# A change to a kernel

A Trainium2 kernel in raw Bass. Each change is traced through the code before it is run; then its result is given, and at the end why.

## The inputs

The reference program's inputs, by name, type and shape:

~~~text
x: float32 [4, 512, 512]
itok_BxS_13_99985: int32 [4, 512]
ctx_2048: float32 [4, 512, 512]
mask_BxS2_ik0: int32 [4, 512]
L0_attn_q_w: float32 [512, 512]
L0_attn_k_w: float32 [512, 512]
L0_attn_v_w: float32 [512, 512]
L0_attn_q_b: float32 [512]
L0_attn_k_b: float32 [512]
L0_attn_v_b: float32 [512]
L0_attn_out_w: float32 [512, 512]
L0_attn_out_b: float32 [512]
L0_ffn_w1: float32 [2048, 512]
L0_ffn_b1: float32 [2048]
L0_ffn_w2: float32 [512, 2048]
L0_ffn_b2: float32 [512]
L1_attn_w_qkv: float32 [1536, 512]
L1_attn_b_qkv: float32 [1536]
L1_attn_w_out: float32 [512, 512]
L1_attn_b_out: float32 [512]
L1_xattn_Wq: float32 [512, 512]
L1_xattn_bq: float32 [512]
L1_xattn_Wk: float32 [512, 512]
L1_xattn_bk: float32 [512]
L1_xattn_Wv: float32 [512, 512]
L1_xattn_bv: float32 [512]
L1_xattn_Wo: float32 [512, 512]
L1_xattn_bo: float32 [512]
L1_xattn_ln_gamma: float32 [512]
L1_xattn_ln_beta: float32 [512]
L1_xattn_residual_scale: float32 []
L1_ffn_weight: float32 [512, 512]
L1_ffn_weight_scale: float32 []
L1_ffn_bias: float32 [512]
~~~

## The kernel

This version passes the check below. Parts that the changes do not touch are left out, as marked.

~~~python
from contextlib import ExitStack
import math
import concourse.bass as bass
from concourse import mybir
P = 128
NB = 4
S = 512
D = 512
NH = 16
HD = D // NH
T = S // P
C = D // P
# ... lines 13 to 16 left out
WSCALE = 64.0
# ... lines 18 to 20 left out
SIGN_PART = D * INNER // P // SIGN_PARTS
NSLOT = NB * T + NE - 1
# ... lines 23 to 29 left out
AX = mybir.AxisListType
# ... lines 31 to 34 left out
RMAX = bass.bass_isa.ReduceOp.max
# ... lines 36 to 43 left out
        self.at, self.sem, self.per, self.base, self.n = phase.at, sem, per, b * per, 0
# ... lines 45 to 51 left out
class Machine:
    def __init__(self, nc, ctx, io):
        self.nc, self.ctx, self.io = nc, ctx, io
        sb = lambda name, shape, dt: ctx.enter_context(nc.sbuf_tensor(name, shape, dt))
        self.x = sb("x", [P, NB * T, D], F32)
        self.xn = sb("xn", [P, T, D], F32)
        self.xt = sb("xt", [P, 2, C, S], F16)
        self.w = sb("w", [P, 4, 2, C, D], F16)
        self.raw = sb("raw", [P, 2, C, D], F32)
        self.arena = sb("arena", [P, ARENA], F32)
        matrix = lambda a: a.rearrange("p (c o) -> p c o", c=C)
        self.tails = [matrix(self.arena[:, ARENA - (k + 1) * C * D:ARENA - k * C * D]) for k in (1, 0)]
        self.signs = self.arena[:, ARENA - C * INNER:].bitcast(F16)
        self.abs_sums = sb("abs_sums", [P, 2 * SIGN_PARTS], F32)
        self.turned = self.xt[:].rearrange("p a c t -> p (a c t)").bitcast(F32).rearrange("p (c o) -> p c o", c=C)
        self.raws = [self.raw[:, 0], self.raw[:, 1]]
        self.ident = sb("ident", [P, P], F32)
        self.ident16 = sb("ident16", [P, P], F16)
        self.place = sb("place", [P, NB * T], I32)
        self.slot_expert = sb("slot_expert", [P, NSLOT], I32)
        self.mhalf = sb("mhalf", [P, T], F32)
        self.carrier = sb("carrier", [P, 1], F32)
        self.eps = sb("eps", [P, T], F32)
        self.stats = sb("stats", [P, T, 6], F32)
# ... lines 76 to 82 stand in the diff
        self.sems, self.count, self.first = {}, {}, {}
        self.used = 0
# ... lines 85 to 96 left out
    def take(self, n, dt=F32):
        words = (n + 1) // 2 if dt == F16 else n
        a = self.arena[:, self.used:self.used + words]
        self.used += words
        assert self.used <= ARENA, self.used
        return a if dt == F32 else a.bitcast(dt)
    def take_back(self, g, b, tiles=None):
        for t in range(b * T, (b + 1) * T) if tiles is None else [b * T + k for k in tiles]:
            g.indirect_dma_start(self.x[:, t, :], None, self.io["sorted_y"][:, :], bass.IndirectOffsetOnAxis(self.place[:, t:t + 1], 0),
                                 compute_op=ALU.add).then_inc(self.gathered[b] if b else self.gathered_first[t], 16)
# ... lines 107 to 114 left out
def slot(ap, i):
    return ap[:, bass.ds(i, 1), :].rearrange("p a n -> p (a n)")
class Norm:
    def __init__(self, m, name, calls):
        self.m = m
        self.sums = m.sem(f"{name}_bn_sums", calls * T)
        self.moments = m.sem(f"{name}_moments", calls * T)
        self.rstd_ready = m.sem(f"{name}_rstd_ready", calls)
        self.eps_added = m.sem(f"{name}_eps_added", calls)
        self.xn_ready = m.sem(f"{name}_xn_ready", calls * T)
        self.at = counter(m.start)
    def dve_stats(self, v, src, tiles):
        for i in tiles:
            v.bn_stats(self.m.stats[:, i, :], src(i)).then_inc(self.sums, 1)
# ... lines 129 to 147 left out
    def pool(self, g, b):
        m = self.m
        g.wait_ge(*self.at(self.moments, b * T + T))
        g.tensor_tensor(m.rstd[:], m.mv[:, :, 1:2].rearrange("p t a -> p (t a)"), m.eps[:],
                        ALU.add).then_inc(self.eps_added, 1)
        g.wait_ge(*self.at(self.eps_added, b + 1))
        g.tensor_tensor(m.rstd[:], m.rstd[:], m.mhalf[:], ALU.pow).then_inc(self.rstd_ready, 1)
class Phase:
    def __init__(self, m, name):
        self.m, self.name = m, name
        self.following = None
        self.at = counter(m.next_phase())
        self.io = m.io
# ... lines 161 to 166 left out
    def sp_following(self, sp):
        if self.following:
            self.following.sp_early(sp)
# ... lines 170 to 175 left out
    def act_early(self, act): pass
    def dve(self, v): pass
    def pool(self, g): pass
    def sp(self, sp): pass
class Start(Phase):
    def __init__(self, m):
        super().__init__(m, "start")
        s, take = self.sem, m.take
        self.x_loaded, self.const = self.sems("x_loaded", 2, 16), s("const_loaded", 16 * 4)
# ... lines 185 to 189 left out
        self.own, self.total, self.before, self.rank = (e_t(take(n)) for _ in range(4))
# ... lines 191 to 198 left out
    def sp(self, sp):
        m, io = self.m, self.io
# ... lines 201 to 210 left out
    def pool(self, g):
        g.memset(self.m.mhalf[:], -0.5).then_inc(self.consts, 1)
        g.memset(self.m.eps[:], EPS).then_inc(self.consts, 1)
        g.wait_ge(*self.at(self.consts, 2))
        self.norm.pool(g, 0)
# ... lines 216 to 248 left out
        last = slice(NB * T - 1, NB * T)
# ... lines 250 to 279 left out
        self.m, self.at, self.mats, self.bufs, self.early = phase.m, phase.at, mats, bufs, early
        n = len(mats)
        self.loaded = [phase.sem(f"weight_loaded{k}", 16) for k in range(n)]
        self.high_done, self.low_done = phase.sem("weight_high", n), phase.sem("weight_low", n - by_pool)
# ... lines 284 to 308 left out
    def pool(self, g, n):
        g.wait_ge(*self.at(self.scaled, n + 1))
        g.tensor_tensor(flat(self.m.w[:, n, 1]), flat(self.buf(n)), flat(self.m.w[:, n, 0]), ALU.subtract).then_inc(self.pool_low_done, 1)
# ... lines 312 to 328 left out
class Attention(Phase):
    NPROJ = 2 * C
    def __init__(self, m, name, mats, bufs, early, q_bias, k_bias, v_bias, out_bias, rope=False, cross=False):
        super().__init__(m, name)
        self.weights = Weights(self, mats, bufs, early, 0 if rope else 3 if cross else 2, 0 if rope else 2)
        self.rope, self.cross = rope, cross
        self.biases = (k_bias, q_bias)
        self.v_bias, self.out_bias = v_bias, out_bias
        take = m.take
# ... lines 338 to 348 left out
        self.ctxn, self.sums, self.inverse = take(S), take(S), take(NQ)
        self.ob = take(D)
        self.vrows, self.pick = take(D, F16), take(P, F16)
# ... lines 352 to 356 left out
        if cross:
            self.cth = m.raw[:, 1].rearrange("p c o -> p (c o)").bitcast(F16).rearrange("p (a c t) -> p a c t", a=2, c=C)
# ... lines 359 to 368 stand in the diff
        if rope:
            self.place_now, self.pool_carrier = take(T, I32), take(1)
# ... lines 371 to 373 left out
        self.vb, self.vhigh = self.pt[:, 1, 0:D], self.pt[:, 1, D:2 * D].bitcast(F16)[:, 0:D]
# ... lines 375 to 378 left out
        if cross:
            self.delta = take(T * D).rearrange("p (t d) -> p t d", t=T)
# ... lines 381 to 424 left out
        self.x_done = s("x_done", cross * NB * T)
        self.nconst = 16 * (4 + 3 * rope + 4 * cross)
        self.nconsts = 6 if cross else 2
        self.const, self.consts_done = s("const_loaded", self.nconst), s("consts_done", self.nconsts)
    def wait_free(self, eng, item, b):
        k, before = self.place[item][0], self.ahead.get(item, (None,))
# ... lines 431 to 434 left out
    def wait_full(self, eng, item, b):
        k, u = self.place[item]
        eng.wait_ge(*self.at(self.bank_full[k], b * self.uses + u + 1))
# ... lines 438 to 463 left out
    def make_plan(self, first):
# ... lines 465 to 483 left out
        for n, (place, kinds) in enumerate(places):
            for kind in kinds:
                item = (kind, count[kind])
                slot = count["p"] % 2 if kind == "p" and n < lead else 0
# ... lines 488 to 508 left out
    def sp(self, sp):
        m, io = self.m, self.io
        row = lambda a: a.rearrange("(a n) -> a n", a=1).broadcast_to([P, D])
# ... lines 512 to 514 left out
        if self.rope:
            loads += [(self.cos, io["rope_cos"]), (self.sin, io["rope_sin"]), (self.rot, io["rope_rot"])]
        if self.cross:
            loads += [(self.gamma, row(io["L1_xattn_ln_gamma"])), (self.beta, row(io["L1_xattn_ln_beta"])),
                      (self.rs, io["L1_xattn_residual_scale"].rearrange("(a n) -> a n", a=1).broadcast_to([P, 1])),
                      (self.mask, io["mask_cols"])]
        for dst, src in loads:
            sp.dma_start(dst, src).then_inc(self.const, 16)
        self.weights.sp_rest(sp)
        if self.rope:
# ... lines 525 to 554 stand in the diff
                sp.wait_ge(*self.at(self.fl, b * self.NPROJ + 4 * half + (2 * (n + 1) if self.cross else n + 3)))
                for r, part in enumerate(parts):
                    for j in range(HG):
                        sp.dma_start(stack[HD * r:HD * (r + 1)].rearrange("p (c j) t -> p c j t", j=HG)[:, 2 * half:2 * half + 2, j, :],
                                     self.qf[HD * j:HD * (j + 1), w, part, 2 * half:2 * half + 2]).then_inc(self.stacked[half], 16)
# ... lines 560 to 565 stand in the diff
                     self.mt[0:HG * T, g % 2, :]).then_inc(self.mdma[g % 2], 16)
    def sp_early(self, sp):
        self.weights.sp_early(sp)
        if self.cross:
            sp.dma_start(self.m.raw[:, 0], self.io["ctxT"][0:D, :].rearrange("(c p) o -> p c o", p=P)).then_inc(self.audio_loaded, 16)
# ... lines 571 to 586 left out
    def pe_turn_max(self, pe, g, b):
# ... lines 588 to 593 left out
        pe.transpose(self.slot_banks(item, b)[0:HG * T, 0, 0:P], self.mx[:, g % 2].rearrange("p h t -> p (h t)"),
                     self.m.ident[:]).then_inc(self.slot_full[0], 1)
# ... lines 596 to 812 left out
    def act_audio(self, act, n, c):
        act.wait_ge(*self.at(self.audio_loaded, n * 16 + 16))
        act.activation(self.cth[:, 0, c], self.m.raw[:, 0, c], ACT.Copy, scale=WSCALE).then_inc(self.audio_high, 1)
    def dve_audio(self, v, n):
        v.wait_ge(*self.at(self.audio_high, n * C + C))
        v.scalar_tensor_tensor(out=flat(self.cth[:, 1]), in0=flat(self.m.raw[:, 0]), scalar=WSCALE, in1=flat(self.cth[:, 0]),
                               op0=ALU.mult, op1=ALU.subtract).then_inc(self.audio_low, 1)
    def vscale(self):
        return WSCALE * WSCALE if self.cross else WSCALE
    def act_value_bias(self, act):
        act.activation(self.vrows[0:HD, :], self.vb[0:HD, :], ACT.Copy, scale=self.vscale()).then_inc(self.bias_highs, 1)
        act.activation(self.vhigh[HD:2 * HD, :], self.vb[HD:2 * HD, :], ACT.Copy, scale=self.vscale()).then_inc(self.bias_highs, 1)
    def dve_value_bias(self, v):
        v.wait_ge(*self.at(self.bias_highs, 2))
        v.scalar_tensor_tensor(out=self.vrows[HD:2 * HD, :], in0=self.vb[HD:2 * HD, :], scalar=self.vscale(),
                               in1=self.vhigh[HD:2 * HD, :], op0=ALU.mult, op1=ALU.subtract).then_inc(self.bias_low, 1)
    def act_values(self, act, i, b):
        item = ("v", i)
        self.wait_full(act, item, b)
        act.activation(self.v[:, i, :], self.bank(item), ACT.Copy, scale=1.0 / self.vscale()).then_inc(self.bank_free[self.place[item][0]], 1)
    def act_context(self, act, g, b):
        act.wait_ge(*self.at(self.pv_done, b * NH + T * (g + 1)))
        act.wait_ge(*self.at(self.cl, b * C + g))
        act.activation(self.ctxn, self.m.ps[:, 6, :], ACT.Copy).then_inc(self.ctx_free, 1)
    def act_context_high(self, act, g, b):
        act.wait_ge(*self.at(self.normed, b * C + g + 1))
        act.activation(self.ct[:, 0, g, :], self.ctxn, ACT.Copy).then_inc(self.ch, 1)
    def act(self, act):
        descale = 1.0 / WSCALE
# ... lines 842 to 844 left out
        for n in range(self.weights.ahead, 4):
            self.weights.act(act, n)
# ... lines 847 to 862 stand in the diff
            act.wait_ge(*self.at(self.out_full, NB * T))
# ... lines 864 to 870 stand in the diff
            item = ("proj", n)
            w, c = self.proj_of(n)
# ... lines 873 to 879 left out
            s = descale if w or not self.cross else descale / WSCALE
            if n < 2 and not self.cross and not isinstance(b, int):
                act.wait_ge(*self.at(self.out_added, (b - 1) * T))
            act.activation(self.qb[:, n % 2, :], self.bank(item), ACT.Identity, scale=s,
                           bias=self.pb[:, C * w + c:C * w + c + 1]).then_inc(self.bank_free[self.place[item][0]], 1)
            if not self.rope:
                self.wait_read(act, item, b)
                self.act_wait_chunks(act, n, b)
                act.activation(self.qf[:, w, 0, c, :], self.qb[:, n % 2, :], ACT.Copy).then_inc(self.fh, 1)
# ... lines 889 to 899 left out
        for u in range(NH):
            g, kb = divmod(u, T)
            for h in range(2):
                act.wait_ge(*self.at(self.st_full[h], b * NH + u + 1))
                if self.cross:
                    act.wait_ge(*self.at(self.pv_done, b * NH + max(u - 1, 0)))
                else:
                    self.act_wait_block(act, u, h, b)
                act.activation(self.p(u)[:, 2 * h * S:(2 * h + 2) * S], flat(self.m.ps[:, 2 * h:2 * h + 2, :]),
                               ACT.Exp, scale=SOFTMAX_SCALE).then_inc(self.exp_done[h], 1)
            if kb == 0 and g and self.cross:
                self.act_context(act, g - 1, b)
            if kb == T - 1 and g:
                self.act_context_high(act, g - 1, b)
            for kind, n in self.planned(u, 3):
# ... lines 915 to 921 stand in the diff
            act.wait_ge(*self.at(self.out_added, b * T + i - 1))
        else:
            act.wait_ge(*self.at(self.t1_ready if self.rope else self.fl, (b + 2) * self.NPROJ))
        act.activation(self.qb[:, i % 2, :], self.bank(("out", i)), ACT.Copy, scale=1.0 / WSCALE).then_inc(self.out_free, 1)
    def act_wait_block(self, act, u, h, b):
        before = u - 3
# ... lines 928 to 930 left out
        if before >= 0:
            act.wait_ge(*self.at(self.values_done, b * NH + before + 1))
# ... lines 933 to 948 left out
    def dve_pair(self, v, p, b):
# ... lines 950 to 952 left out
        v.tensor_reduce(self.mx[:, g % 2, j:j + 2, t:t + 1].rearrange("p h t -> p (h t)"), self.slot_banks(item, b),
                        AX.X, ALU.max).then_inc(self.slot_free[self.slots[item][0]], 1)
# ... lines 955 to 974 left out
    def dve_read_sums(self, v, g, b):
# ... lines 976 to 980 left out
        v.transpose(self.sums, self.m.ps[:, 7, :]).then_inc(self.sums_read, 1)
    def dve_reciprocals(self, v, g, b):
        v.wait_ge(*self.at(self.sums_read, b * C + g + 1))
        one = self.inverse.rearrange("p (n k) -> p n k", k=1)
        v.reciprocal(one, blocked(self.sums)[:, :, 0:1]).then_inc(self.reciprocals, 1)
        v.wait_ge(*self.at(self.reciprocals, b * C + g + 1))
        v.transpose(blocked(self.sums), one.broadcast_to([P, NQ, HD])).then_inc(self.inverted, 1)
# ... lines 988 to 990 left out
    def dve_multiply(self, v, g, b):
# ... lines 992 to 994 left out
        v.tensor_tensor(self.ctxn, self.context(g), self.sums, ALU.mult).then_inc(self.normed, 1)
    def dve_last_low(self, v, b):
        g = C - 1
        v.wait_ge(*self.at(self.ch, b * C + C))
        v.tensor_tensor(self.ct[:, 1, g, :], self.ctxn, self.ct[:, 0, g, :], ALU.subtract).then_inc(self.cl, 1)
    def dve(self, v):
# ... lines 1001 to 1008 left out
        if self.cross:
            v.wait_ge(*self.at(self.const, n))
            v.wait_ge(*self.at(self.consts_done, 1))
            v.tensor_scalar(self.hi, self.mask, 0.5, CLIP_HIGH - CLIP_LOW, ALU.is_gt, ALU.mult).then_inc(self.consts_done, 1)
            v.tensor_scalar(self.rs, self.rs, 0.0, 0.3, ALU.max, ALU.min).then_inc(self.consts_done, 1)
            v.wait_ge(*self.at(self.consts_done, 3))
            v.tensor_scalar(self.hi, self.hi, CLIP_LOW, None, ALU.add).then_inc(self.consts_done, 1)
            v.tensor_scalar(self.rs64, self.rs, 1.0 / WSCALE, None, ALU.mult).then_inc(self.consts_done, 1)
            v.tensor_scalar(self.ob, self.ob, self.rs, None, ALU.mult).then_inc(self.consts_done, 1)
# ... lines 1018 to 1025 stand in the diff
            self.dve_batch(v, b)
        self.dve_context(v, C - 1, NB - 1)
        self.dve_last_low(v, NB - 1)
        for i in range(T):
            self.dve_out(v, i, NB - 1)
        if self.rope:
            self.dve_final_moments(v, NB - 1)
            self.dve_final_apply(v, NB - 1)
            for n in range(NE):
# ... lines 1035 to 1046 stand in the diff
            v.scalar_tensor_tensor(out=self.delta[:, i, :], in0=self.bank(item), scalar=self.rs64, in1=self.ob,
# ... lines 1048 to 1054 stand in the diff
        v.wait_ge(*self.at(self.bias_added, b * T + i + 1))
        v.scalar_tensor_tensor(out=xs, in0=self.bank(("out", i)), scalar=1.0 / WSCALE, in1=xs,
                               op0=ALU.mult, op1=ALU.add).then_inc(self.out_added, 1)
    def dve_final_moments(self, v, b):
        v.wait_ge(*self.at(self.out_added, b * T + T))
        v.wait_ge(*self.at(self.sent, b))
        v.tensor_copy(self.place_now, self.m.place[:, bass.ds(b * T, T)]).then_inc(self.place_ready, 1)
        self.ynorm.dve_moments(v, b, lambda i: slot(self.m.x, b * T + i))
    def dve_final_apply(self, v, b):
        self.ynorm.dve_apply(v, b, lambda i: slot(self.m.x, b * T + i), lambda i: self.normed_tokens(b)[:, i, :])
# ... lines 1065 to 1086 left out
    def dve_add(self, v, n, b):
# ... lines 1088 to 1091 left out
        for h in range(2):
            cols = slice(2 * h * S, (2 * h + 2) * S)
            v.wait_ge(*self.at(self.exp_done[h], b * NH + 2 * n + 2))
            v.tensor_tensor(self.pair_sum[:, cols], self.p(2 * n)[:, cols], self.p(2 * n + 1)[:, cols], ALU.add).then_inc(self.paired, 1)
    def dve_self_heads(self, v, b):
        m = self.m
        first = isinstance(b, int)
        nb = (b + 1) % NB
        own = lambda i: slot(m.x, nb * T + i)
        for u in range(NH):
# ... lines 1102 to 1123 left out
            for i in range(T):
                if u == (6, 6, 8, 8)[i] if self.rope else u == (4, 4, 6, 6)[i]:
                    self.norm.dve_apply(v, b, own, lambda i: m.xn[:, i, :], [i])
    def dve_rotate(self, v, n, b):
        item = ("rot", n)
        self.wait_full(v, item, b)
# ... lines 1130 to 1136 stand in the diff
        for i in range(T):
            d = self.delta[:, i, :]
            v.scalar_tensor_tensor(out=d, in0=d, scalar=m.mv[:, i, 0:1], in1=self.gamma,
                                   op0=ALU.subtract, op1=ALU.mult).then_inc(self.scaled, 1)
# ... lines 1141 to 1146 stand in the diff
                                   op0=ALU.mult, op1=ALU.add).then_inc(self.x_done, 1)
        v.wait_ge(*self.at(self.x_done, b * T + T))
        v.memset(m.carrier[:], 0.0)
        final = lambda i: slot(m.x, b * T + i)
        self.ynorm.dve_moments(v, b, final)
        self.ynorm.dve_apply(v, b, final, lambda i: m.xn[:, i, :])
        v.tensor_copy(m.final_mean[:, bass.ds(b * T, T)], m.mv[:, :, 0:1].rearrange("p t a -> p (t a)")).then_inc(self.kept, 1)
        v.tensor_copy(m.final_rstd[:, bass.ds(b * T, T)], m.rstd[:]).then_inc(self.kept, 1)
# ... lines 1155 to 1160 stand in the diff
            if g and kb == 1:
                self.dve_read_sums(v, g - 1, b)
                self.dve_reciprocals(v, g - 1, b)
            for h in range(2):
                p = self.p(u)[:, 2 * h * S:(2 * h + 2) * S]
                v.wait_ge(*self.at(self.exp_done[h], b * NH + u + 1))
# ... lines 1167 to 1170 left out
    def pool_context(self, g, c, b):
        g.wait_ge(*self.at(self.inverted, b * C + c + 1))
        g.wait_ge(*self.at(self.ctx_free, b * (C - 1) + c + 1))
        g.tensor_tensor(self.ctxn, self.ctxn, self.sums, ALU.mult).then_inc(self.normed, 1)
        self.pool_context_low(g, c, b)
    def pool_context_low(self, g, c, b):
        g.wait_ge(*self.at(self.ch, b * C + c + 1))
        g.tensor_tensor(self.ct[:, 1, c, :], self.ctxn, self.ct[:, 0, c, :], ALU.subtract).then_inc(self.cl, 1)
    def pool(self, g):
        m = self.m
        g.memset(self.pick[0:2 * HD, :], 0.0).then_inc(self.pick_made, 1)
        g.wait_ge(*self.at(self.pick_made, 1))
        for k in range(2):
            g.memset(self.pick[k * HD:k * HD + 1, :], 1.0).then_inc(self.pick_made, 1)
        g.wait_ge(*self.at(self.pick_made, 3))
        if self.rope:
            g.wait_ge(*self.at(self.const, self.nconst))
        if self.cross:
            self.pool_cross(g)
            return
        self.pool_self(g, 0, True)
        with g.Fori(1, NB) as b:
            self.pool_self(g, b, False)
        if self.rope:
            self.ynorm.pool(g, NB - 1)
            self.pool_scatter(g, NB - 1)
            g.wait_ge(self.scattered, NB * (16 * T))
        else:
            self.following.pool_ahead(g)
    def pool_self(self, g, b, first):
# ... lines 1201 to 1213 left out
        if not first:
            for i in range(T):
                xs = slot(m.x, (b - 1) * T + i)
# ... lines 1217 to 1242 left out
    def pool_scatter(self, g, b):
        m = self.m
        g.wait_ge(*self.at(self.ynorm.xn_ready, b * T + T))
# ... lines 1246 to 1251 left out
    def pool_bias(self, g, bias, b):
        g.wait_ge(*self.at(self.norm.xn_ready, b * T))
        for i in range(T):
            xs = slot(self.m.x, b * T + i)
            g.tensor_tensor(xs, xs, bias, ALU.add).then_inc(self.bias_added, 1)
    def pool_cross(self, g):
# ... lines 1258 to 1260 left out
        def batch(b, last):
            for n in range(half, self.NPROJ):
                self.pool_low(g, n, b)
            self.norm.pool(g, b)
            g.wait_ge(*self.at(self.const, self.nconst))
# ... lines 1266 to 1272 stand in the diff
                for n in range(1, half):
                    self.pool_low(g, n, b + 1)
            self.ynorm.pool(g, b)
        with g.Fori(0, NB - 1) as b:
            batch(b, False)
        batch(NB - 1, True)
    def pool_low(self, g, n, b):
# ... lines 1280 to 1282 left out
        g.tensor_tensor(self.qf[:, w, 1, c, :], src[:, n % 2, :], self.qf[:, w, 0, c, :],
                        ALU.subtract).then_inc(self.fl, 1)
# ... lines 1285 to 1288 left out
def flat(ap):
    return ap.rearrange("p a b -> p (a b)")
class Experts(Phase):
# ... lines 1292 to 1295 left out
        take = m.take
        self.positive, self.junk = take(SIGN_PART), take(SIGN_PART)
        pair = lambda dt=F32: take(2 * D, dt).rearrange("p (n d) -> p n d", n=2)
        self.xs, self.gate, self.a, self.ys = pair(), pair(), pair(), pair()
# ... lines 1300 to 1315 left out
        peeled, last = 4, NSLOT // 2 * 2
# ... lines 1317 to 1341 left out
    def dve_part(self, v, r, j):
        raw = flat(self.m.raw[:, j])[:, 0:SIGN_PART]
# ... lines 1344 to 1369 left out
        at = self.m.slot_expert[0:1, s:s + 1] if isinstance(s, int) else self.m.slot_expert[0:1, bass.ds(s, 1)]
        return pe.value_load(at, min_val=0, max_val=NE - 1)
# ... lines 1372 to 1442 left out
    def pool(self, g):
        m = self.m
        for k in range(2):
            g.wait_ge(*self.at(self.slot_stored[k], 16 * ((NSLOT + 1 - k) // 2)))
class BitMlp(Phase):
# ... lines 1448 to 1450 left out
        take = m.take
# ... lines 1452 to 1458 left out
        self.ms, self.am, self.r, self.top, self.inv, self.f, self.alpha = (take(2 * T) for _ in range(7))
# ... lines 1460 to 1466 left out
        self.const = s("const_loaded", 32)
# ... lines 1468 to 1486 left out
    def sp(self, sp):
        io, m = self.io, self.m
        row = lambda a, n: a.rearrange("(a n) -> a n", a=1).broadcast_to([P, n])
# ... lines 1490 to 1565 left out
        return act.activation(out, turned, ACT.Identity, bias=self.neghalf)
# ... lines 1567 to 1611 left out
    def row_factors(self, v, ch, cols, dim, which, r, alpha, done=None):
# ... lines 1613 to 1621 left out
        last = v.scalar_tensor_tensor(out=self.f[:, c], in0=self.inv[:, c], scalar=127.0 * d, in1=r, op0=ALU.mult, op1=ALU.mult)
# ... lines 1623 to 1661 left out
    def dve_step(self, v, b, i, has, first=False, last=False):
# ... lines 1663 to 1688 left out
        if has(4):
# ... lines 1690 to 1692 left out
            xs = slot(m.x, (b - 1) * T + i)
# ... lines 1694 to 1732 left out
    def pool_step(self, g, b, i, has, first=False, last=False):
# ... lines 1734 to 1738 left out
        if has(0):
# ... lines 1740 to 1744 left out
            xs = slot(m.x, b * T + i)
            g.tensor_tensor(xs, xs, self.b2, ALU.add).then_inc(self.bias_added, 1)
# ... lines 1747 to 1750 left out
    def pool(self, g):
        m = self.m
        g.memset(self.averager, -1.0 / (INNER * D)).then_inc(self.consts, 1)
        g.memset(self.magic, MAGIC_HALF).then_inc(self.consts, 1)
        g.memset(self.neghalf, -HALF).then_inc(self.consts, 1)
        m.take_back(g, 0, (0, 1))
        for i in range(T):
            g.wait_ge(*self.at(self.first_power, i + 1))
            g.tensor_tensor(self.roots[:, i, :], self.squares[:, i, :], m.mhalf[:, 0:2], ALU.pow).then_inc(self.first_powered, 1)
            if i < 2:
                m.take_back(g, 0, (2 + i,))
            else:
                m.take_back(g, 1, (2 * i - 4, 2 * i - 3))
        g.wait_ge(*self.at(self.const, 32))
        g.wait_ge(*self.at(self.first_factors, T))
        self.steps(self.pool_step, g)
        self.following.pool_ahead(g)
class Fp8Linear(Phase):
    FLOOR = 1.5 * 2.0 ** 14
    def __init__(self, m, name):
        super().__init__(m, name)
# ... lines 1772 to 1786 stand in the diff
        self.y_full, self.y_free = s("y_full0", NB * T), s("y_free0", NB * T)
        self.stored = s("stored", 16 * NB * T)
# ... lines 1789 to 1810 stand in the diff
        pe.wait_ge(*self.at(self.q_done, tile + 1))
        if tile >= T:
            pe.wait_ge(*self.at(self.bank_free, tile - T + 1))
        for c in range(C):
            last = pe.transpose(m.ps[:, i, 0:256].bitcast(F16)[:, c * P:(c + 1) * P], self.q[:, i, c * P:(c + 1) * P], m.ident16[:])
        last.then_inc(self.bank_full, 1)
    def pe_tile(self, pe, tile):
# ... lines 1818 to 1821 left out
        pe.matmul(m.ps[:, 4 + i, :], self.pick[0:96, :], self.bias_parts[0:96, :], start=True, stop=False)
        for c in range(C):
            for a in range(2):
                last = pe.matmul(m.ps[:, 4 + i, :], m.xt[:, b % 2, c, i * P:(i + 1) * P], m.w[:, 0, a, c, :],
# ... lines 1826 to 1831 stand in the diff
        pe.wait_ge(*self.at(self.bias_part, 6))
        pe.wait_ge(*self.at(self.pick_made, 4))
# ... lines 1834 to 1837 left out
    def act_value(self, act, tile):
# ... lines 1839 to 1841 left out
        act.activation(self.val[:, i, :], self.m.x[:, tile, :], ACT.Identity, scale=self.factor[:, tile:tile + 1],
                       bias=self.shift[:, tile:tile + 1]).then_inc(self.val_done, 1)
        act.wait_ge(*self.at(self.val_done, tile + 1))
        act.activation(self.size[:, i, :], self.val[:, i, :], ACT.Abs, scale=2.0 ** 20).then_inc(self.size_done, 1)
    def act_turned(self, act, tile):
        m, (b, i) = self.m, divmod(tile, T)
        act.wait_ge(*self.at(self.bank_full, tile + 1))
        if b >= 2:
# ... lines 1850 to 1856 stand in the diff
            self.act_turned(act, tile)
            if tile + T < NB * T:
                self.act_value(act, tile + T)
    def dve_round(self, v, tiles):
        val, size = (lambda i: self.val[:, i % T, :]), (lambda i: self.size[:, i % T, :])
        for i in tiles:
            v.wait_ge(*self.at(self.size_done, i + 1))
            v.scalar_tensor_tensor(out=val(i), in0=size(i), scalar=self.FLOOR, in1=val(i), op0=ALU.max, op1=ALU.add).then_inc(self.summed, 1)
        for i in tiles:
# ... lines 1866 to 1868 left out
            v.scalar_tensor_tensor(out=self.q[:, i % T, :], in0=size(i), scalar=self.FLOOR, in1=val(i), op0=ALU.max,
                                   op1=ALU.subtract).then_inc(self.q_done, 1)
    def dve_sum(self, v, tile):
        v.wait_ge(*self.at(self.y_full, tile + 1))
        xs = self.m.x[:, tile, :]
        v.scalar_tensor_tensor(out=xs, in0=self.m.ps[:, 4 + tile % T, :], scalar=1.0 / WSCALE, in1=xs,
                               op0=ALU.mult, op1=ALU.add).then_inc(self.y_free, 1)
# ... lines 1876 to 1891 stand in the diff
            self.dve_round(v, [i])
        for tile in range(0, NB * T, 2):
            if tile + T < NB * T:
# ... lines 1895 to 1909 stand in the diff
        g.tensor_scalar(self.bias[0:64, :], self.bias[0:64, :], WSCALE, None, ALU.mult).then_inc(self.bias_part, 1)
        for k in (1, 2):
            g.wait_ge(*self.at(self.bias_part, 2 * k))
            rest = self.bias[0:96 - 32 * k, :]
            g.tensor_tensor(rest, rest, part(k), ALU.subtract).then_inc(self.bias_part, 1)
            g.wait_ge(*self.at(self.bias_part, 2 * k + 1))
            g.tensor_copy(part(k), rest).then_inc(self.bias_part, 1)
def program(nc, io, stages):
    with ExitStack() as ctx:
        m = Machine(nc, ctx, io)
        phases = stages(m, io)
        for ph, following in zip(phases, phases[1:]):
# ... lines 1922 to 2004 left out
def kernel(**inputs):
# ... lines 2006 to 2010 left out
    io = {k: nc.dram_tensor(f"in_{k}", v.shape, _mybir.dt.from_np(v.dtype), kind="ExternalInput").ap() for k, v in arrays.items()}
    for name in ("sorted_x", "sorted_y"):
        io[name] = nc.dram_tensor(name, (NSLOT * P, D), F32, kind="Internal").ap()
    io["out"] = nc.dram_tensor("out", (NB, S, D), F32, kind="ExternalOutput").ap()
# ... lines 2015 to 2017 left out
~~~

## The check

Each version is built for the chip and then run in the instruction-level simulator with its race detector on. The run must end, and the outputs must be finite and agree with the reference within bounds. A version can fail by a data race, a semaphore race, a deadlock, NaN or inf, wrong values, a read of memory that it has not written, or a refusal by the build. The simulator fills memory that was never written with NaN and refuses most reads of bytes that still belong to an earlier tile.

## Change 1, to the kernel above

~~~diff
--- before.py
+++ after.py
@@ -76,7 +76,7 @@
         self.mv = sb("mv", [P, T, 2], F32)
         self.rstd = sb("rstd", [P, T], F32)
         self.final_mean, self.final_rstd = sb("final_mean", [P, NB * T], F32), sb("final_rstd", [P, NB * T], F32)
-        self.final_peak = sb("final_peak", [P, NB], F32)
+        self.final_peak = sb("final_peak", [P, NB - 1 + T], F32)
         self.fp8_scale = sb("fp8_scale", [P, 2], F32)
         self.ps = ctx.enter_context(nc.psum_tensor("ps", [P, 8, 512], F32))
         self.phase_end = ctx.enter_context(nc.semaphore("phase_end"))
@@ -359,10 +359,10 @@
             self.gamma, self.beta = take(D), take(D)
             self.rs, self.rs64 = take(1), take(1)
             self.mask, self.hi = take(NB * T, I32), take(NB * T)
-            self.audio_loaded, self.audio_high, self.audio_low = s("audio_loaded", 16 * (NB + 1)), s("audio_high", C * (NB + 1)), s("audio_low", NB + 1)
+            self.audio_loaded, self.audio_high, self.audio_low = s("audio_loaded", 16 * NB), s("audio_high", C * NB), s("audio_low", NB)
             self.clipped = self.sems("clipped", 2, NB * NH)
             self.dnorm = Norm(m, "delta", NB)
-            self.peak = s("peaks", NB)
+            self.peak = s("peaks", NB + T)
             self.kept = s("final_kept", 2 * NB)
         if cross or rope:
             self.ynorm = Norm(m, "final_norm", NB)
@@ -525,30 +525,32 @@
             m.start_late(sp)
         sp.wait_ge(*self.at(self.const, 16 * len(loads)))
         if self.cross:
-            with sp.Fori(0, NB) as b:
+            with sp.Fori(0, NB - 1) as b:
                 self.sp_batch(sp, b)
+            self.sp_batch(sp, NB - 1, True)
         else:
             self.sp_batch(sp, 0)
             with sp.Fori(1, NB) as b:
                 self.sp_batch(sp, b)
-        if self.cross:
-            sp.wait_ge(*self.at(self.audio_low, NB + 1))
-        else:
+        if not self.cross:
             self.weights.wait(sp, len(self.weights.mats) - 1)
         if self.rope:
             sp.wait_ge(*self.at(self.slot_free[0], self.slot_count(0, NB)))
             sp.wait_ge(*self.at(self.sent, NB - 1))
-        self.sp_following(sp)
+        if not self.cross:
+            self.sp_following(sp)
         if self.rope:
             self.following.weights.sp_rest(sp)
-    def sp_batch(self, sp, b):
+    def sp_batch(self, sp, b, last=False):
         m, io = self.m, self.io
         self.of_batch(b)
         if self.cross:
-            nb = (b + 1) % NB
             sp.wait_ge(*self.at(self.audio_low, b + 1))
+        if last:
+            self.sp_following(sp)
+        elif self.cross:
             sp.dma_start(m.raw[:, 0],
-                         io["ctxT"][bass.ds(nb * D, D), :].rearrange("(c p) o -> p c o", p=P)).then_inc(self.audio_loaded, 16)
+                         io["ctxT"][bass.ds((b + 1) * D, D), :].rearrange("(c p) o -> p c o", p=P)).then_inc(self.audio_loaded, 16)
         for half in range(2):
             order = ((0, self.kst, (0, 0, 1)), (1, self.qst, (0, 1, 0)))
             for n, (w, stack, parts) in enumerate(reversed(order) if self.cross else order):
@@ -560,6 +562,9 @@
         if not self.cross:
             for g in range(C):
                 self.sp_maxima(sp, g, b)
+        if last:
+            self.wait_full(sp, ("v", T - 1), b)
+            self.following.sp_behind_values(sp)
     def sp_maxima(self, sp, g, b):
         self.slot_wait(sp, self.slot_free, ("m", g), b, 1)
         sp.dma_start(self.qst[3 * HD:3 * HD + 1, HG * g:HG * (g + 1), :].rearrange("p h t -> p (h t)"),
@@ -847,16 +852,17 @@
         act.wait_ge(*self.at(self.const, self.nconst))
         self.act_value_bias(act)
         if self.cross:
-            with act.Fori(0, NB) as b:
+            with act.Fori(0, NB - 1) as b:
                 self.act_batch(act, b)
                 self.act_context_high(act, C - 1, b)
+            self.act_batch(act, NB - 1, True)
+            self.act_context_high(act, C - 1, NB - 1)
+            self.act_sizes(act, NB - 1)
         else:
             self.act_batch(act, 0)
             with act.Fori(1, NB) as b:
                 self.act_batch(act, b)
             self.act_context_high(act, C - 1, NB - 1)
-        if self.cross:
-            self.following.act_early(act)
         if self.rope:
             for n in range(NE - 1):
                 self.following.weights.act(act, n)
@@ -864,7 +870,12 @@
             self.following.weights.act(act, NE - 1)
         else:
             self.following.act_ahead(act)
-    def act_batch(self, act, b):
+    def act_sizes(self, act, b):
+        for i in range(T):
+            act.wait_ge(*self.at(self.ynorm.moments, b * T + i + 1))
+            act.activation(self.m.xn[:, i, :], slot(self.m.x, b * T + i), ACT.Abs, scale=-1.0,
+                           bias=self.m.mv[:, i, 0:1]).then_inc(self.ynorm.xn_ready, 1)
+    def act_batch(self, act, b, last=False):
         descale = 1.0 / WSCALE
         self.of_batch(b)
         for n in range(self.NPROJ):
@@ -915,7 +926,10 @@
                 if kind == "x":
                     self.act_turn_x(act, n, b)
             if self.cross and NH // 2 <= u < NH // 2 + C:
-                self.act_audio(act, b + 1, u - NH // 2)
+                if last:
+                    self.following.act_weight(act, u - NH // 2)
+                else:
+                    self.act_audio(act, b + 1, u - NH // 2)
     def act_out(self, act, i, b):
         act.wait_ge(*self.at(self.out_full, b * T + i + 1))
         if i >= 2:
@@ -1018,8 +1032,9 @@
             v.wait_ge(*self.at(self.consts_done, 6))
         self.dve_value_bias(v)
         if self.cross:
-            with v.Fori(0, NB) as b:
+            with v.Fori(0, NB - 1) as b:
                 self.dve_cross_batch(v, b)
+            self.dve_cross_batch(v, NB - 1, True)
             return
         self.dve_batch(v, 0)
         with v.Fori(1, NB) as b:
@@ -1035,12 +1050,15 @@
                 self.following.weights.dve(v, n)
         else:
             self.following.dve_ahead(v)
-    def dve_cross_batch(self, v, b):
+    def dve_cross_batch(self, v, b, last=False):
         m = self.m
         nb = (b + 1) % NB
         self.norm.dve(v, b, lambda i: slot(m.x, nb * T + i), lambda i: m.xn[:, i, :])
         self.dve_heads(v, b)
-        self.dve_audio(v, b + 1)
+        if last:
+            self.following.dve_weight(v)
+        else:
+            self.dve_audio(v, b + 1)
         for i in range(T):
             item = ("out", i)
             self.wait_full(v, item, b)
@@ -1048,7 +1066,7 @@
                                    op0=ALU.mult, op1=ALU.add).then_inc(self.bank_free[self.place[item][0]], 1)
         for i in range(T):
             self.wait_read(v, ("out", i), b)
-        self.dve_delta(v, b)
+        self.dve_delta(v, b, last)
     def dve_out(self, v, i, b):
         xs = slot(self.m.x, b * T + i)
         v.wait_ge(*self.at(self.out_full, b * T + i + 1))
@@ -1130,7 +1148,7 @@
         v.wait_ge(*self.at(self.t1_ready, b * self.NPROJ + n + 1))
         v.wait_ge(*self.at(self.fl, b * self.NPROJ + max(n - 1, 0)))
         v.tensor_tensor(self.qr[:, n % 2, :], self.bank(item), self.t1[:, n % 2, :], ALU.add).then_inc(self.rotated, 1)
-    def dve_delta(self, v, b):
+    def dve_delta(self, v, b, last):
         m = self.m
         self.dnorm.dve_moments(v, b, lambda i: self.delta[:, i, :])
         v.wait_ge(*self.at(self.dnorm.moments, b * T + T))
@@ -1141,6 +1159,9 @@
         v.wait_ge(*self.at(self.dnorm.rstd_ready, b + 1))
         v.wait_ge(*self.at(self.bias_added, b * T + T))
         v.wait_ge(*self.at(self.scaled, b * T + T))
+        if last:
+            self.dve_last_peaks(v, b)
+            return
         for i in range(T):
             xs = slot(m.x, b * T + i)
             v.scalar_tensor_tensor(out=xs, in0=self.delta[:, i, :], scalar=m.rstd[:, i:i + 1], in1=xs,
@@ -1155,6 +1176,32 @@
         v.wait_ge(*self.at(self.ynorm.xn_ready, b * T + T))
         v.tensor_reduce(slot_col(m.final_peak, b), flat(m.xn[:]), AX.X, ALU.max, apply_absolute_value=True).then_inc(self.peak, 1)
         v.wait_ge(*self.at(self.peak, b + 1))
+    def dve_last_peaks(self, v, b):
+        m = self.m
+        peaks = m.final_peak[:, NB - 1:NB - 1 + T]
+        def peak(i):
+            v.wait_ge(*self.at(self.ynorm.xn_ready, b * T + i + 1))
+            v.tensor_reduce(peaks[:, i:i + 1], m.xn[:, i, :], AX.X, ALU.max).then_inc(self.peak, 1)
+        for i in range(T):
+            xs = slot(m.x, b * T + i)
+            v.scalar_tensor_tensor(out=xs, in0=self.delta[:, i, :], scalar=m.rstd[:, i:i + 1], in1=xs,
+                                   op0=ALU.mult, op1=ALU.add).then_inc(self.x_done, 1)
+            v.wait_ge(*self.at(self.x_done, b * T + i + 1))
+            v.memset(m.carrier[:], 0.0)
+            self.ynorm.dve_stats(v, lambda i: slot(m.x, b * T + i), (i,))
+            v.wait_ge(*self.at(self.ynorm.sums, b * T + i + 1))
+            v.memset(m.carrier[:], 0.0)
+            v.bn_aggr(m.mv[:, i, :], m.stats[:, i, :]).then_inc(self.ynorm.moments, 1)
+            if i:
+                peak(i - 1)
+        v.wait_ge(*self.at(self.ynorm.moments, b * T + T))
+        v.tensor_copy(m.final_mean[:, b * T:(b + 1) * T], m.mv[:, :, 0:1].rearrange("p t a -> p (t a)")).then_inc(self.kept, 1)
+        v.wait_ge(*self.at(self.ynorm.rstd_ready, b + 1))
+        v.tensor_copy(m.final_rstd[:, b * T:(b + 1) * T], m.rstd[:]).then_inc(self.kept, 1)
+        peak(T - 1)
+        v.wait_ge(*self.at(self.peak, b + T))
+        v.tensor_tensor(peaks, peaks, m.rstd[:], ALU.mult).then_inc(self.peak, 1)
+        v.wait_ge(*self.at(self.peak, b + T + 1))
     def dve_heads(self, v, b):
         for u in range(NH):
             g, kb = divmod(u, T)
@@ -1266,7 +1313,9 @@
             self.pool_bias(g, self.beta, b)
             for c in range(C - 1):
                 self.pool_context(g, c, b)
-            if not last:
+            if last:
+                self.following.pool_parts(g)
+            else:
                 self.pool_low(g, 0, b + 1)
             self.dnorm.pool(g, b)
             if not last:
@@ -1772,15 +1821,16 @@
         take = m.take
         tiles = lambda a: a.rearrange("p (n d) -> p n d", n=T)
         self.val, self.size, self.q = tiles(take(T * D)), tiles(take(T * D)), tiles(take(T * D, F16))
-        self.bias, self.bias_parts, self.pick = take(D), take(D // 2).bitcast(BF16), take(P // 2).bitcast(BF16)
-        self.top = take(4)
+        space = m.w[:, 2].rearrange("p a c d -> p (a c d)").bitcast(F32)
+        self.bias, self.bias_parts, self.pick = space[:, 0:D], space[:, D:D + D // 2].bitcast(BF16), space[:, 2 * D:2 * D + P // 2].bitcast(BF16)
+        self.top, self.row_peak = take(4), take(P)
         self.factor, self.shift = take(NB * T), take(NB * T)
         self.ws, self.ws64 = m.fp8_scale[:, 0:1], m.fp8_scale[:, 1:2]
         s = self.sem
         self.weight_loaded, self.weight_scale = s("weight_loaded0", 16), s("weight_scale", 16)
         self.const, self.ws_done, self.pick_made = s("const_loaded", 16), s("weight_scale64", 1), s("pick_made", 4)
-        self.whigh, self.wlow, self.peak = s("weight_high", 1), s("weight_low", 1), s("peaks", 1)
-        self.allred, self.scale = s("peak_all", 1), s("scale_ready", 4)
+        self.whigh, self.wlow, self.peak = s("weight_high", C), s("weight_low", 1), s("peaks", 1)
+        self.peak_turned, self.scale = s("peak_turned", 2), s("scale_ready", 6)
         self.bias_part = s("bias_part", 6)
         self.val_done, self.size_done, self.summed, self.q_done = (s(n, NB * T) for n in ("input_scaled", "size_done", "summed", "rounded"))
         self.bank_full, self.bank_free = s("bank_full0", NB * T), s("bank_free0", NB * T)
@@ -1789,22 +1839,28 @@
     def sp_early(self, sp):
         sp.dma_start(self.m.raw[:, 0], self.io["L1_ffn_weightT"].rearrange("(c p) o -> p c o", p=P)).then_inc(self.weight_loaded, 16)
         sp.dma_start(self.ws, self.row("L1_ffn_weight_scale", P, 1)).then_inc(self.weight_scale, 16)
+    def sp_behind_values(self, sp):
+        sp.dma_start(self.bias, self.row("L1_ffn_bias", P, D)).then_inc(self.const, 16)
     def row(self, name, p, n):
         return self.io[name].rearrange("(a n) -> a n", a=1).broadcast_to([p, n])
-    def act_early(self, act):
-        act.wait_ge(*self.at(self.weight_scale, 16))
-        act.activation(self.ws64, self.ws, ACT.Copy, scale=WSCALE).then_inc(self.ws_done, 1)
-        act.wait_ge(*self.at(self.ws_done, 1))
-        act.wait_ge(*self.at(self.weight_loaded, 16))
-        act.activation(self.m.w[:, 0, 0], self.m.raw[:, 0], ACT.Copy, scale=self.ws64).then_inc(self.whigh, 1)
+    def act_weight(self, act, c):
+        if c == 0:
+            act.wait_ge(*self.at(self.weight_scale, 16))
+            act.activation(self.ws64, self.ws, ACT.Copy, scale=WSCALE).then_inc(self.ws_done, 1)
+            act.wait_ge(*self.at(self.ws_done, 1))
+            act.wait_ge(*self.at(self.weight_loaded, 16))
+        act.activation(self.m.w[:, 0, 0, c], self.m.raw[:, 0, c], ACT.Copy, scale=self.ws64).then_inc(self.whigh, 1)
+    def dve_weight(self, v):
+        m = self.m
+        v.wait_ge(*self.at(self.whigh, C))
+        v.scalar_tensor_tensor(out=flat(m.w[:, 0, 1]), in0=flat(m.raw[:, 0]), scalar=self.ws64,
+                               in1=flat(m.w[:, 0, 0]), op0=ALU.mult, op1=ALU.subtract).then_inc(self.wlow, 1)
     def sp(self, sp):
         io, m = self.io, self.m
-        sp.dma_start(self.bias, self.row("L1_ffn_bias", P, D)).then_inc(self.const, 16)
         for tile in range(NB * T):
             b, i = divmod(tile, T)
             sp.wait_ge(*self.at(self.y_free, tile + 1))
             sp.dma_start(io["out"][b, i * P:(i + 1) * P, :], m.x[:, tile, :]).then_inc(self.stored, 16)
-        sp.wait_ge(*self.at(self.const, 16))
         sp.wait_ge(*self.at(self.stored, 16 * NB * T))
     def pe_turn(self, pe, tile):
         m, i = self.m, tile % T
@@ -1826,6 +1882,11 @@
                                  start=False, stop=c == C - 1 and a == 1)
         last.then_inc(self.y_full, 1)
     def pe(self, pe):
+        m = self.m
+        pe.wait_ge(*self.at(self.peak, 1))
+        pe.transpose(m.ps[0:1, 7, 0:P], self.top[:, 0:1], m.ident[:]).then_inc(self.peak_turned, 1)
+        pe.wait_ge(*self.at(self.scale, 2))
+        pe.transpose(m.ps[:, 6, 0:1], self.row_peak[0:1, :], m.ident[0:1, 0:1]).then_inc(self.peak_turned, 1)
         for i in range(T):
             self.pe_turn(pe, i)
         pe.wait_ge(*self.at(self.wlow, 1))
@@ -1850,7 +1911,7 @@
             act.wait_ge(*self.at(self.y_full, tile - 2 * T + 1))
         act.activation(m.xt[:, b % 2, :, i * P:(i + 1) * P], tile3(m.ps[:, i, 0:256].bitcast(F16)), ACT.Copy).then_inc(self.bank_free, 1)
     def act(self, act):
-        act.wait_ge(*self.at(self.scale, 4))
+        act.wait_ge(*self.at(self.scale, 6))
         for tile in range(T):
             self.act_value(act, tile)
         for tile in range(NB * T):
@@ -1876,16 +1937,17 @@
     def dve(self, v):
         m = self.m
         v.tensor_reduce(self.top[:, 0:1], m.final_peak[:], AX.X, ALU.max).then_inc(self.peak, 1)
-        v.wait_ge(*self.at(self.whigh, 1))
-        v.scalar_tensor_tensor(out=flat(m.w[:, 0, 1]), in0=flat(m.raw[:, 0]), scalar=self.ws64,
-                               in1=flat(m.w[:, 0, 0]), op0=ALU.mult, op1=ALU.subtract).then_inc(self.wlow, 1)
-        v.wait_ge(*self.at(self.allred, 1))
-        v.tensor_scalar(self.top[:, 2:3], self.top[:, 1:2], 1.0 / 448.0, 1e-7, ALU.mult, ALU.max).then_inc(self.scale, 1)
+        v.wait_ge(*self.at(self.peak_turned, 1))
+        v.tensor_reduce(self.top[0:1, 1:2], m.ps[0:1, 7, 0:P], AX.X, ALU.max).then_inc(self.scale, 1)
         v.wait_ge(*self.at(self.scale, 1))
+        v.tensor_scalar(self.row_peak[0:1, :], m.ps[0:1, 7, 0:P], self.top[0:1, 1:2], None, ALU.max).then_inc(self.scale, 1)
+        v.wait_ge(*self.at(self.peak_turned, 2))
+        v.tensor_scalar(self.top[:, 2:3], m.ps[:, 6, 0:1], 1.0 / 448.0, 1e-7, ALU.mult, ALU.max).then_inc(self.scale, 1)
+        v.wait_ge(*self.at(self.scale, 3))
         v.reciprocal(self.top[:, 3:4], self.top[:, 2:3]).then_inc(self.scale, 1)
-        v.wait_ge(*self.at(self.scale, 2))
+        v.wait_ge(*self.at(self.scale, 4))
         v.tensor_scalar(self.factor, m.final_rstd[:], self.top[:, 3:4], -1.0, ALU.mult, ALU.mult).then_inc(self.scale, 1)
-        v.wait_ge(*self.at(self.scale, 3))
+        v.wait_ge(*self.at(self.scale, 5))
         v.scalar_tensor_tensor(out=self.shift, in0=m.final_mean[:], scalar=-1.0, in1=self.factor,
                                op0=ALU.mult, op1=ALU.mult).then_inc(self.scale, 1)
         for i in range(T):
@@ -1895,15 +1957,13 @@
                 self.dve_round(v, [tile + T, tile + T + 1])
             for k in range(2):
                 self.dve_sum(v, tile + k)
-    def pool(self, g):
-        g.wait_ge(*self.at(self.peak, 1))
-        g.partition_all_reduce(self.top[:, 1:2], self.top[:, 0:1], P, RMAX).then_inc(self.allred, 1)
+    def pool_parts(self, g):
+        g.wait_ge(*self.at(self.const, 16))
         g.memset(self.pick[0:96, :], 0.0).then_inc(self.pick_made, 1)
         g.wait_ge(*self.at(self.pick_made, 1))
         for k in range(3):
             g.memset(self.pick[32 * k:32 * k + 1, :], 1.0).then_inc(self.pick_made, 1)
         g.wait_ge(*self.at(self.pick_made, 4))
-        g.wait_ge(*self.at(self.const, 16))
         part = lambda k: self.bias_parts[0:96 - 32 * k, :]
         g.tensor_scalar(part(0), self.bias[0:96, :], WSCALE, None, ALU.mult).then_inc(self.bias_part, 1)
         g.wait_ge(*self.at(self.bias_part, 1))
~~~

### Trace

1. Hunks in order.
- `final_peak` widens from NB to NB-1+T = 7 columns.
- `audio_*` totals fall to NB rounds; `peaks` becomes NB+T = 8.
- SP: cross loop runs 0..2, then `sp_batch(sp, 3, True)`; `sp_following` moves inside it; `sp_behind_values` is new.
- ACT: loop 0..2, peeled batch, `act_sizes` writes `m.xn`; `act_weight` replaces `act_audio` in the last batch.
- DVE: peeled batch, `dve_weight`, `dve_last_peaks`.
- Pool: `pool_parts` in the last batch.
- Fp8Linear: bias, parts and pick move to `m.w[:, 2]`; `row_peak` is taken; `weight_high` is C, `scale` is 6, `peak_turned` is 2; PE transposes use banks 7 and 6; `partition_all_reduce` goes.

2. Audio counts. The first load in `sp_early` gives `audio_loaded` 16; batches 0, 1, 2 load parts 1, 2, 3, reaching 64 = 16*NB. ACT runs `act_audio(b + 1)` for b = 0..2 and DVE `dve_audio(b + 1)` likewise, so with round 0 the totals are 16 and 4, equal to the declared numbers. In the last batch SP waits `audio_low` 4, which `dve_audio(3)` in batch 2 supplies. No wait on NB+1 remains in a printed line.

3. Does the weight DMA overwrite `raw[:, 0]` too soon? It is issued by `self.sp_following(sp)` after `audio_low` 4. The last DVE read of audio 3 carries that increment, and it followed `audio_high` 16, which covers ACT's reads. Both readers are done. `ws` lands in `fp8_scale`, a dedicated tensor.

4. Can ACT hang at u = 8? `act_weight(act, 0)` waits `weight_scale` 16 and `weight_loaded` 16. Both DMAs precede SP's batch-3 stacking and depend only on batch 2. Chunks c = 0..3 give `whigh` 4 at u = 11; `dve_weight` after `dve_heads` waits C = 4. DVE's heads need exponentials and context work ahead of it, and the planned `x` turns. No cycle appears.

5. Does `act_weight` write `m.w[:, 0, 0, c]` while PE still reads matrix 0? The biases are `(k_bias, q_bias)` and `C * w + c` puts k at w = 0; the low pass for `range(half, NPROJ)` at the head of a batch, with `order` reversed for cross, makes k the late half of a batch's own projections. The scores at u = 8 need all of k, and ACT has itself evacuated those banks. If matrix 0 is k the order holds. The line mapping a projection to its `m.w` index is left out; bias parts placed in matrix 2 behind the `v` items agree with the order k, q, v, out. `dve_weight` writes the low half later still.

6. Bias staging in `m.w[:, 2]`: 2*4*512 fp16 are 2048 fp32 words. Bias is 0:512, parts 512:768, pick 1024:1088, disjoint. SP issues the DMA after `self.wait_full(sp, ("v", T - 1), b)`. The Trainium skill states that matmuls start and complete in program order, so a full v item 3 means that earlier v matmuls have read the matrix. Pool waits `const` 16 before its first read and before its memset of `pick`, so its writes follow the same event. PE reads after `bias_part` 6 and `pick_made` 4.

7. Can Pool's new wait hold the chain up for ever? `pool_parts` sits after contexts 0..2; the v items come before the heads, and so before those contexts. SP's stacking waits need `fl` of batch 3, which Pool issued at the batch's head. Then `dnorm.pool` follows, which DVE awaits. It is delayed, not circular.

8. `act_sizes` against `dve_last_peaks`, b = 3. i = 0: DVE writes x, waits `x_done` 13, increments `sums` to 13, waits 13, `bn_aggr` makes `moments` 13. ACT waits 13, reads x and `mv[:, 0, 0:1]` as a [P,1] bias, writes `xn[:, 0]`, `xn_ready` 13. i = 1: moments 14, then `peak(0)` waits 13. i = 3: moments 16, `peak(2)` waits 15. The final `peak(3)` waits 16. Totals are NB*T = 16 each. `xn_ready` has DVE increments up to 12 and ACT ones after; ACT cannot fire before `moments` 13, which follows DVE's batch-2 wait for 12. No two increments compete.

9. Who else touches `m.xn` then? `norm.dve` still fills it for nb = 0 and PE turns it. ACT's `act_turn_x` evacuations precede `act_sizes` on ACT, so PE's reads are finished. `m.mv` of the delta norm: its readers, `scaled` 16 and Pool's `rstd_ready` 4, were awaited before `if last:`. Pool's ynorm rewrites `m.rstd` only after `moments` 16, past the last `x_done` wait on the old value.

10. Peak arithmetic: batches 0..2 give `peaks` 3, four reductions 7, wait b+T = 7, product 8, wait 8. Columns 3..6 hold max|x-mean|, multiplied by positive `rstd` after `rstd_ready` 4. This equals the maximum of |xn|. All seven columns are written before `top[:, 0:1]` is reduced. The `kept` copies precede the awaited product on the same DVE queue, as they preceded the reduce.

11. Cross-partition maximum. `transpose(ps[0:1, 7, 0:P], top[:, 0:1], ident)`: [128,1] gives [1,128] fp32. DVE reduces to `top[0:1, 1:2]` (`scale` 1), fills `row_peak[0:1]` with the maximum (2). PE waits 2 and turns [1,128] with a [1,1] identity into `ps[:, 6, 0:1]`. DVE then runs 3, 4, 5, 6; ACT waits 6. Each DVE instruction has at most one PSUM tensor input, which the Trainium skill allows. PE writes bank 6 after DVE's bank-7 work is complete.

12. Are banks 6 and 7 reused too early by `pe_tile`? It follows `pe_turn`, which waits `q_done`, which depends on ACT and hence on `scale` 6. Closed. `top` columns 0 and 1 are different bytes, so DVE's write does not meet PE's read.

13. Removed waits: SP's `const` wait is replaced by Pool's; Fp8's Pool method is now the empty base one. Shared names such as `const_loaded`, `weight_high` and `pick_made` had their cross totals reached at that phase's start, so early increments meet the next base. Arena use shrinks; SBUF growth is 12 bytes per partition.

14. A python int b = 3 now reaches `act_batch`, `dve_heads` and `sp_batch`. The printed `isinstance` test in ACT is guarded by `not self.cross`; `of_batch` and some wait helpers are left out. No printed line treats this b as a first batch.

15. No fault follows from the printed lines. The riskiest new access is ACT's write to `m.w[:, 0, 0, c]` during the last heads, closed by ACT's earlier evacuation of the k banks with `act.activation(self.qb[:, n % 2, :], self.bank(item), ...)`. The forecast is a pass, with a data race on matrix 0 as the residual possibility.

Verdict before the run: it passes the check (chance of passing: 77 in 100).

### Result

The version passed the check.

## Why change 1 passed

A near version failed with a data race:

~~~text
RaceCondition: Single-core race (core 0)
READ(mv) without proper synchronization with prior op WRITE(mv) which is DVE instruction #1715, but this READ is only synchronized with DVE instructions through #1713.
Prior Instruction I-12249 : DVE BNStatsAggregate out=[dt.float32@mv_set+6:[[8, 128], [1, 2]]] in=[dt.float32@stats_set+18:[[24, 128], [1, 6]]]  update:S[final_norm_moments]++1
Current Instruction I-12252 : DVE TensorCopy out=[dt.float32@final_mean_set+12:[[16, 128], [1, 4]]] in=[dt.float32@mv_set:[[8, 128], [2, 4]]]  update:S[final_kept]++1
~~~

From that version to this one:

~~~diff
--- before.py
+++ after.py
@@ -1195,4 +1195,5 @@
             if i:
                 peak(i - 1)
+        v.wait_ge(*self.at(self.ynorm.moments, b * T + T))
         v.tensor_copy(m.final_mean[:, b * T:(b + 1) * T], m.mv[:, :, 0:1].rearrange("p t a -> p (t a)")).then_inc(self.kept, 1)
         v.wait_ge(*self.at(self.ynorm.rstd_ready, b + 1))
~~~

The easiest break is in `dve_last_peaks`, where the Vector engine reads all four means soon after writing the last one. At i = 3, b = 3, `v.bn_aggr(m.mv[:, i, :], m.stats[:, i, :])` brings `moments` to 16. The only DVE wait that follows it in the loop is inside `peak(2)`: `xn_ready` 15, which ACT raises after `moments` 15. That covers `bn_aggr` for i = 2, not i = 3. `v.wait_ge(*self.at(self.ynorm.moments, b * T + T))` waits for 16 before `v.tensor_copy(m.final_mean[...], m.mv[:, :, 0:1]...)`.

The near version differs by that line alone. Its message names I-12249, the `BNStatsAggregate` into `mv_set+6` (two floats per tile, so i = 3), and I-12252, the `TensorCopy` of `mv` into `final_mean`. The copy was synchronized through DVE #1713, likely the last `bn_stats` awaited by `sums` 16; the write is #1715. The `rstd_ready` wait comes after the copy.

The deciding rule, from the message and the skill page on VectorE: queue order does not make a same-engine read after write safe. That page also measured that one intervening DVE op removes the stale read, and `peak(2)` intervenes here, so harm from the near version on a chip is unclear (not run).

The trace in hindsight. The forecast was right, but no step tested the read in the near version's message. Steps 8 and 10 trace the counts to `moments` 16 and the `kept` copies without naming the DVE wait for 16 between them; step 15 ranks another access as riskiest.

Step 5 is false at "makes k the late half of a batch's own projections". `4 * half + 2 * (n + 1)` with the reversed order gives q at `fl` 2 and 6, k at 4 and 8: two q, then two k, in each half. Step 7's "which Pool issued at the batch's head" holds only for `range(half, self.NPROJ)`: `self.pool_low(g, 0, b + 1)` and the loop over `range(1, half)` issue the first `half` of batch 3 at the end of batch 2, which is earlier still, so its conclusion stands.

Steps 5, 6 and 14 rested on left-out lines: the matrix index, the order k, q, v, out, and the wait helpers. The pass settles those doubts for the checker only.

To carry over. When a loop over tiles is pipelined so that its waits trail by one tile, check that an instruction after the loop that reads every tile's result waits for the last tile's count, even on the same Vector queue.
